# A change to a kernel

A Trainium2 kernel in Tile for eight cores. Each change is traced through the code before it is run; then its result is given, and at the end why.

## The inputs

From the reference program:

~~~python
kernel_name = 'mk_seq_postln_d1_jaxref_r4_9e5422'
~~~

The reference program's inputs, by name, type and shape, before any split over the cores:

~~~text
L0_attn_x: bfloat16 [4, 1024, 512]
L0_attn_Wq_sem: bfloat16 [512, 512]
L0_attn_Wk_sem: bfloat16 [512, 128]
L0_attn_Wq_geo: bfloat16 [512, 512]
L0_attn_Wk_geo: bfloat16 [512, 128]
L0_attn_Wv: bfloat16 [512, 256]
L0_attn_Wo: bfloat16 [1024, 512]
L0_attn_logit_scale: bfloat16 [16]
L0_ffn_SU_ug: bfloat16 [512]
L0_ffn_SU_dp: bfloat16 [2048]
L0_ffn_Wscale_ug: bfloat16 [4096]
L0_ffn_Wscale_dp: bfloat16 [512]
L0_ffn_W_up: bfloat16 [2048, 512]
L0_ffn_W_gate: bfloat16 [2048, 512]
L0_ffn_W_down: bfloat16 [512, 2048]
~~~

## The kernel

This version passes the check below.

~~~python
import numpy as np
import ml_dtypes
import concourse.bass as bass
import concourse.tile as tile
from concourse import mybir
from contextlib import ExitStack
F32 = mybir.dt.float32
BF = mybir.dt.bfloat16
ACT = mybir.ActivationFunctionType
ALU = mybir.AluOpType
AX = mybir.AxisListType
ALL8 = ("core_a", "core_b", "hbm")
NEG = -1.0e9
def input_shard_spec():
    return {
        "L0_attn_x": (("core_a", "core_b"), None, None),
        "L0_ffn_W_up": (ALL8, None),
        "L0_ffn_W_gate": (ALL8, None),
        "L0_ffn_W_down": (ALL8, None),
        "L0_ffn_Wscale_dp": (ALL8,),
    }
def _bf(a):
    return np.ascontiguousarray(np.asarray(a, np.float32).astype(ml_dtypes.bfloat16))
C_ID, C_H, C_HN, C_DS, C_M4, C_M8, C_M2, C_VM, C_END = 0, 128, 256, 384, 400, 404, 412, 414, 478
T_C, T_K, T_QR, T_M, T_LM, T_END = 0, 432, 560, 1584, 1632, 2144
def _tables():
    t = {}
    inv = 1.0 / 10000.0 ** (np.arange(0, 32, 2, dtype=np.float64) / 32)
    h1 = np.array([[1.0]])
    for _ in range(7):
        h1 = np.block([[h1, h1], [h1, -h1]])
    p = np.arange(128)
    c = np.zeros((128, C_END))
    c[:, C_ID : C_ID + 128] = np.eye(128)
    c[:, C_H : C_H + 128] = h1
    c[:, C_HN : C_HN + 128] = -h1
    c[p, C_DS + p % 16] = 1
    c[p, C_M4 + p // 32] = 1
    c[p, C_M8 + p // 16] = 1
    c[p, C_M2 + p // 64] = 1
    for j in range(8):
        c[p, C_VM + 8 * j + (2 * j + p // 64) % 8] = 1
    t["const"] = _bf(c)
    tri = np.where(p[None, :] <= p[:, None], 0.0, NEG)
    tb, ab = [], []
    for h in range(2):
        rem = [384 * h + 128 * j for j in range(3)] + [384 * (1 - h) + 128 * j for j in range(3)]
        loc = [768 + 128 * h, 768 + 128 * (1 - h)]
        m = np.zeros((128, T_END))
        cw = np.zeros((128, 6, 2, 33))
        for j, base in enumerate(rem):
            a = (base + p)[:, None] * inv[None, :]
            for b in range(2):
                sl = slice(64 * b, 64 * b + 64)
                cw[sl, j, b, 0:16] = np.cos(a[sl]) / 64
                cw[sl, j, b, 16:32] = np.sin(a[sl]) / 64
                cw[sl, j, b, 32] = 1 / 64
        m[:, 0:396] = cw.reshape(128, 396)
        m[:, 428] = 1 / 256
        k = []
        for base in loc:
            a = (base + p)[:, None] * inv[None, :]
            cc, ss = np.cos(a), np.sin(a)
            k.append(np.concatenate([cc, cc, -ss, ss], 1))
        m[:, T_K : T_K + 128] = np.stack(k, 1).reshape(128, 128)
        own = np.concatenate([384 * h + np.arange(384), loc[0] + p])
        ang = own[None, :] * inv[p % 16][:, None]
        m[:, T_QR : T_QR + 512] = np.cos(ang)
        m[:, T_QR + 512 : T_QR + 1024] = np.sin(ang)
        blk_end = np.concatenate([[s + 63, s + 127] for s in rem])
        a_ = np.ones((128, 4))
        b_ = np.zeros((128, 2))
        mk = np.zeros((128, 4, 12))
        for j, base in enumerate(rem[:3] + loc[:1]):
            pos = base + p
            mk[:, j] = np.where(blk_end[None, :] <= pos[:, None], 0.0, NEG)
            none = pos < 63
            a_[none, j] = 0.0
            if j == 0:
                b_[none] = [1 / 268.0, 256 / 268.0]
        m[:, T_M : T_M + 48] = mk.reshape(128, 48)
        m[:, T_LM : T_LM + 512] = np.concatenate([tri, np.full((128, 128), NEG if h == 0 else 0.0)] * 2, 1)
        tb.append(m)
        ab.append(np.concatenate([a_, b_], 1))
    t["tab"] = _bf(np.stack(tb))
    t["abtab"] = np.ascontiguousarray(np.stack(ab).astype(np.float32))
    return t
def kernel(tc, ins, outs):
    nc = tc.nc
    out = outs[0]
    tabs = {k: nc.inline_tensor(v, name="tb_" + k) for k, v in _tables().items()}
    V, S, G, PE, SY = nc.vector, nc.scalar, nc.gpsimd, nc.tensor, nc.sync
    pid = SY.partition_id()
    half = SY.snap(pid % 2)
    x_in = ins["L0_attn_x"]
    with ExitStack() as es:
        cst = es.enter_context(tc.sbuf_pool(name="cst", bufs=1))
        wk2 = es.enter_context(tc.sbuf_pool(name="wk2", bufs=2))
        ovp = es.enter_context(tc.sbuf_pool(name="ovp", bufs=1))
        psf = es.enter_context(tc.psum_pool(name="psf", bufs=5))
        psl = es.enter_context(tc.psum_pool(name="psl", bufs=3))
        def ps():
            return psf.tile([128, 512], F32, name="f")
        def pl_():
            return psl.tile([128, 512], F32, name="l")
        def pt():
            return ps()[:].bitcast(BF)
        def ptl():
            return pl_()[:].bitcast(BF)
        K = 1024
        OFF = dict(
            oall=0, oall3a=24 * K, oall3b=28 * K, wqs=0, qg=8 * K, ra=12 * K, rb=14 * K, wqG=16 * K, wT=20 * K, wkg=24 * K, wks=25 * K, wv=26 * K, z=28 * K,
            hB=32 * K, om=36 * K, kgs=36 * K, t1=37 * K, t2=38 * K, hb0=32 * K, hb1=36 * K, bf0=32 * K, bf1=36 * K,
            hA=40 * K, wus=44 * K, wgs=46 * K, selS=48 * K, selG=49 * K, selA=50 * K,
        )
        def sb(shape, dt, name):
            if name in OFF:
                return ovp.tile(shape, dt, name=name, offset=OFF[name])
            return cst.tile(shape, dt, name=name)
        ET = mybir.EngineType
        es.enter_context(tc.manual_schedule(engines={ET.PE, ET.DVE, ET.Activation, ET.Pool}))
        const = sb([128, C_END], BF, "const")
        wus = sb([128, 2, 512], BF, "wus")
        wgs = sb([128, 2, 512], BF, "wgs")
        vec = sb([128, 16], BF, "vec")
        xa = sb([128, 8, 512], BF, "xa")
        xv = x_in[0]
        wkg = sb([128, 4, 128], BF, "wkg")
        wks = sb([128, 4, 128], BF, "wks")
        wv = sb([128, 4, 256], BF, "wv")
        tab = sb([128, T_END], BF, "tab")
        wqs = sb([128, 2, 4, 512], BF, "wqs")
        lsb = sb([128, 16], BF, "lsb")
        wds = sb([64, 16, 128], BF, "wds")
        abtab = sb([128, 6], F32, "abtab")
        wo = sb([128, 8, 512], BF, "wo")
        wsc = ins["L0_ffn_Wscale_ug"]
        def ldx(dst, start, n):
            SY.dma_start(out=dst, in_=xv[bass.ds(start, n * 128), :].rearrange("(j p) d -> p j d", p=128))
        def ldt(a, b):
            SY.dma_start(out=tab[:, a:b], in_=tabs["tab"][bass.ds(half, 1), :, a:b].rearrange("a p n -> p (a n)"))
        gpid = G.partition_id()
        def ldw(dst, nm):
            SY.dma_start(out=dst, in_=ins[nm][:, :].rearrange("(p c) n -> p c n", c=4))
        S.dma_start(out=const[:], in_=tabs["const"][:, :])
        ldx(xa[:, 0:3, :], half * 384, 3)
        ldx(xa[:, 3:4, :], half * 128 + 768, 1)
        ldw(wqs[:, 0], "L0_attn_Wq_sem")
        G.dma_start(out=lsb[:], in_=ins["L0_attn_logit_scale"][:].partition_broadcast(128))
        ldt(0, T_QR)
        ldx(xa[:, 4:7, :], half * (-384) + 384, 3)
        ldx(xa[:, 7:8, :], half * (-128) + 896, 1)
        for u in range(2):
            G.dma_start(
                out=vec[:, 2 * u : 2 * u + 2], in_=wsc[bass.ds(gpid * 256 + 2048 * u, 256)].rearrange("(t p) -> p t", p=128)
            )
        G.dma_start(out=vec[:, 4:6], in_=ins["L0_ffn_SU_dp"][bass.ds(gpid * 256, 256)].rearrange("(t p) -> p t", p=128))
        G.dma_start(out=vec[:, 6:10], in_=ins["L0_ffn_SU_ug"][:].rearrange("(t p) -> p t", p=128))
        ldw(wqs[:, 1], "L0_attn_Wq_geo")
        ldt(T_QR, T_LM)
        ldw(wkg[:], "L0_attn_Wk_geo")
        ldw(wks[:], "L0_attn_Wk_sem")
        ldw(wv[:], "L0_attn_Wv")
        SY.dma_start(out=wus[:], in_=ins["L0_ffn_W_up"][:, :].rearrange("(t p) n -> p t n", p=128))
        SY.dma_start(out=wgs[:], in_=ins["L0_ffn_W_gate"][:, :].rearrange("(t p) n -> p t n", p=128))
        SY.dma_start(out=wo[:], in_=ins["L0_attn_Wo"][:, :].rearrange("(c p) n -> p c n", p=128))
        SY.dma_start(out=abtab[:], in_=tabs["abtab"][bass.ds(half, 1), :, :].rearrange("a p n -> p (a n)"))
        ldt(T_LM, T_END)
        SY.dma_start(out=wds[:].rearrange("p a n -> p (a n)"), in_=ins["L0_ffn_W_down"][:, :])
        G.dma_start(out=vec[0:64, 10:11], in_=ins["L0_ffn_Wscale_dp"][:].rearrange("(t p) -> p t", p=64))
        warm = sb([128, 1], F32, "warm")
        V.memset(warm[:], 0.0)
        S.activation(out=warm[:], in_=warm[:], func=ACT.Exp)
        wz = sb([128, 512], BF, "wz")
        V.memset(wz[:], 0.0)
        kT = sb([128, 4, 2, 256], BF, "kT")
        selA = sb([128, 4, 64], BF, "selA")
        selB = sb([128, 2, 8, 64], BF, "selB")
        V.memset(selA[:], 0.0)
        V.memset(selB[:], 0.0)
        V.memset(kT[:], 0.0)
        p = ps()
        for _ in range(11):
            PE.matmul(p[:], wz[:, 0:128], wz[:], start=True, stop=True)
        ident, hp, hn = (const[:, a : a + 128] for a in (C_ID, C_H, C_HN))
        hm4, hm8, hm2 = const[:, C_M4 : C_M4 + 4], const[:, C_M8 : C_M8 + 8], const[:, C_M2 : C_M2 + 2]
        wug = [sb([128, 8, 1024], BF, f"wug{s}") for s in range(2)]
        wd = sb([128, 8, 1024], BF, "wd")
        ces = ExitStack()
        cc = ces.enter_context(
            tc.collective(replica_groups=[list(range(8))], shared_outs=[wug[0][:], wug[1][:], wd[:]], sems=3)
        )
        selS = sb([128, 4, 4, 32], BF, "selS")
        idg = ident.rearrange("p (g d) -> p g d", g=4)
        G.tensor_copy(selS[:], idg.unsqueeze(2).to_broadcast([128, 4, 4, 32]))
        selG = sb([128, 2, 2, 2, 4, 16], BF, "selG")
        for ch in range(2):
            for s in range(2):
                src = idg[:, 2 * ch : 2 * ch + 2, 16 * s : 16 * s + 16]
                G.tensor_copy(selG[:, ch, s], src.unsqueeze(2).to_broadcast([128, 2, 4, 16]))
        G.tensor_copy(selA[:, :, 0:32], idg)
        for s in range(2):
            G.tensor_copy(selB[:, s, :, 32 + 16 * s : 48 + 16 * s], ident.rearrange("p (h d) -> p h d", h=8))
        lsc = sb([128, 16], F32, "lsc")
        S.activation(out=lsc[:], in_=lsb[:], func=ACT.Exp)
        V.tensor_scalar(out=lsc[:], in0=lsc[:], scalar1=float(1.0 / np.sqrt(32.0)), scalar2=None, op0=ALU.mult)
        def head_scale(mask, n, name):
            tmp = sb([128, 16 // n, n], F32, name + "t")
            V.tensor_tensor(
                out=tmp[:],
                in0=lsc[:].rearrange("p (a n) -> p a n", n=n),
                in1=mask.unsqueeze(1).to_broadcast([128, 16 // n, n]),
                op=ALU.mult,
            )
            r = sb([128, 16 // n], F32, name)
            V.tensor_reduce(out=r[:], in_=tmp[:], axis=AX.X, op=ALU.add)
            return r
        sc4, sc8 = head_scale(hm4, 4, "sc4"), head_scale(hm8, 8, "sc8")
        xT = sb([128, 4, 5, 128], BF, "xT")
        def xpose(slot, tl, eng):
            p = ptl() if slot > 2 else pt()
            for c in range(4):
                PE.transpose(p[:, 128 * c : 128 * c + 128], xa[:, tl, c::4], ident)
            src = p[:, 0:512].rearrange("p (c t) -> p c t", c=4)
            if eng is V:
                V.tensor_copy(xT[:, :, slot, :], src)
            else:
                S.copy(xT[:, :, slot, :], src)
        xpose(0, 0, V)
        xpose(1, 1, S)
        xpose(2, 2, V)
        xpose(3, 3, S)
        xo = xT[:, :, 0:4, :].rearrange("p c t n -> p c (t n)")
        qS = sb([128, 4, 512], BF, "qS")
        for g in range(4):
            p = ps()
            for c in range(4):
                PE.matmul(p[:], wqs[:, 0, c, 128 * g : 128 * g + 128], xo[:, c], start=(c == 0), stop=(c == 3))
            S.activation(out=qS[:, g, :], in_=p[:], func=ACT.Copy, scale=sc4[:, g : g + 1])
        wkx = sb([128, 4, 4, 2, 16], BF, "wkx")
        wkg5 = wkg[:].rearrange("p c (g s d) -> p c g s d", g=4, s=2)
        G.tensor_scalar(out=wkx[:, :, :, 0], in0=wkg5[:, :, :, 1], scalar1=-1.0, scalar2=None, op0=ALU.mult)
        G.tensor_copy(wkx[:, :, :, 1], wkg5[:, :, :, 0])
        z = sb([128, 4, 432], BF, "z")
        for c in range(4):
            p = ps()
            for j in range(6):
                tl = j if j < 3 else j + 1
                PE.matmul(p[:, 66 * j : 66 * j + 66], xa[:, tl, c::4], tab[:, 66 * j : 66 * j + 66], start=True, stop=True)
            PE.matmul(p[:, 396:432], xa[:, 3, c::4], tab[:, 396:432], start=True, stop=False)
            PE.matmul(p[:, 396:432], xa[:, 7, c::4], tab[:, 396:432], start=False, stop=True)
            S.copy(z[:, c], p[:, 0:432])
        zb = z[:, :, 0:396].rearrange("p c (n k) -> p c n k", k=33)
        def zmean(c, n):
            return z[:, c, 32 : 32 + 33 * (n - 1) + 1 : 33]
        wqG = sb([128, 4, 2, 2, 8, 16], BF, "wqG")
        for ch in range(2):
            for s in range(2):
                V.tensor_copy(
                    wqG[:, :, ch, s],
                    wqs[:, 1, :, 256 * ch : 256 * ch + 256].rearrange("p c (h s d) -> p s c h d", h=8, s=2)[:, s],
                )
        qg = sb([128, 2, 2, 512], BF, "qg")
        qr = sb([128, 2, 2, 512], BF, "qr")
        ra = sb([128, 2, 512], BF, "ra")
        rb = sb([128, 2, 512], BF, "rb")
        cosb, sinb = tab[:, T_QR : T_QR + 512], tab[:, T_QR + 512 : T_QR + 1024]
        def q_geo(ch, s):
            p = ps()
            for c in range(4):
                PE.matmul(p[:], wqG[:, c, ch, s].rearrange("p h d -> p (h d)"), xo[:, c], start=(c == 0), stop=(c == 3))
            S.activation(out=qg[:, s, ch, :], in_=p[:], func=ACT.Copy, scale=sc8[:, ch : ch + 1])
        def rope_a(ch):
            G.tensor_tensor(out=qr[:, 0, ch], in0=qg[:, 0, ch], in1=cosb, op=ALU.mult)
            V.tensor_tensor(out=qr[:, 1, ch], in0=qg[:, 0, ch], in1=sinb, op=ALU.mult)
            V.tensor_tensor(out=rb[:, ch], in0=qg[:, 1, ch], in1=cosb, op=ALU.mult)
            V.tensor_tensor(out=ra[:, ch], in0=qg[:, 1, ch], in1=sinb, op=ALU.mult)
        def rope_b(ch):
            V.tensor_tensor(out=qr[:, 1, ch], in0=qr[:, 1, ch], in1=rb[:, ch], op=ALU.add)
            V.tensor_tensor(out=qr[:, 0, ch], in0=qr[:, 0, ch], in1=ra[:, ch], op=ALU.subtract)
        wsu = sb([128, 2], F32, "wsu")
        V.tensor_tensor(out=wsu[:], in0=vec[:, 0:2], in1=vec[:, 4:6], op=ALU.mult)
        sug = sb([128, 4], F32, "sug")
        V.tensor_scalar(out=sug[:], in0=vec[:, 6:10], scalar1=float(512.0**-0.5), scalar2=None, op0=ALU.mult)
        diag = sb([128, 4, 128], BF, "diag")
        for t in range(2):
            V.tensor_scalar(out=diag[:, t], in0=ident, scalar1=wsu[:, t : t + 1], scalar2=None, op0=ALU.mult)
            V.tensor_scalar(out=diag[:, 2 + t], in0=ident, scalar1=vec[:, 2 + t : 3 + t], scalar2=None, op0=ALU.mult)
        wT = sb([128, 4, 2, 2, 128], BF, "wT")
        def w_transpose(c):
            p = ps()
            for s in range(2):
                for u in range(2):
                    r = 2 * s + u
                    PE.matmul(
                        p[:, 128 * r : 128 * r + 128], (wgs if u else wus)[:, s, 128 * c : 128 * c + 128], diag[:, 2 * u + s], start=True, stop=True
                    )
            S.copy(wT[:, c].rearrange("p s u n -> p (s u n)"), p[:])
        q_geo(0, 0)
        q_geo(0, 1)
        xpose(4, 7, S)
        rope_a(0)
        rope_b(0)
        q_geo(1, 0)
        q_geo(1, 1)
        for c in range(4):
            w_transpose(c)
        rope_a(1)
        pg = ps()
        pgv = pg[:, 0:192].rearrange("p (n f) -> p n f", f=16)
        for c in range(4):
            PE.matmul(pgv, wkg[:, c], zb[:, c, :, 0:16], start=(c == 0), stop=False)
        for c in range(4):
            PE.matmul(pgv, wkx[:, c].rearrange("p g s d -> p (g s d)"), zb[:, c, :, 16:32], start=False, stop=(c == 3))
        pm = ps()
        for c in range(4):
            PE.matmul(pm[:, 0:12], wks[:, c], zmean(c, 12), start=(c == 0), stop=(c == 3))
        for g in range(4):
            for c in range(4):
                for s in range(2):
                    PE.matmul(
                        pm[64 * s : 64 * s + 64, 16 + 16 * g : 16 + 16 * g + 13],
                        wv[:, c, 64 * g : 64 * g + 64],
                        zmean(c, 13),
                        start=False,
                        stop=(c == 3),
                        skip_group_check=True,
                    )
        gsel = sb([128, 12, 16], F32, "gsel")
        V.tensor_tensor(out=gsel[:], in0=pgv, in1=const[:, C_DS : C_DS + 16].unsqueeze(1).to_broadcast([128, 12, 16]), op=ALU.mult)
        kp = sb([128, 2, 12], BF, "kp")
        with nc.allow_low_precision(reason="bf16 keys"):
            V.tensor_reduce(out=kp[:, 1], in_=gsel[:], axis=AX.X, op=ALU.add)
        S.copy(kp[:, 0], pm[:, 0:12])
        rope_b(1)
        pr = ps()
        for g in range(4):
            o = pr[:, 12 * g : 12 * g + 12]
            PE.matmul(o, selS[:, g].rearrange("p h d -> p (h d)"), kp[:, 0], start=True, stop=True)
        for ch in range(2):
            for s in range(2):
                o = pr[:, 48 + 12 * (2 * ch + s) : 60 + 12 * (2 * ch + s)]
                PE.matmul(o, selG[:, ch, s].rearrange("p g h d -> p (g h d)"), kp[:, 1], start=True, stop=True)
        kbS = sb([128, 4, 4, 12], BF, "kbS")
        kbG = sb([128, 4, 8, 12], BF, "kbG")
        for kb, off, mask, n in ((kbS, 0, hm4, 4), (kbG, 48, hm8, 8)):
            V.tensor_tensor(
                out=kb[:],
                in0=pr[:, off : off + 48].rearrange("p (a n) -> p a n", a=4).unsqueeze(2).to_broadcast([128, 4, n, 12]),
                in1=mask.unsqueeze(1).unsqueeze(3).to_broadcast([128, 4, n, 12]),
                op=ALU.mult,
            )
        vbd = sb([128, 8, 8, 13], BF, "vbd")
        pvv = pm[:, 16:80].rearrange("p (g n) -> p g n", g=4)[:, :, 0:13]
        vm = const[:, C_VM : C_VM + 64].rearrange("p (j h) -> p j h", j=8)
        for jj in range(2):
            V.tensor_tensor(
                out=vbd[:].rearrange("p (g j) h n -> p j g h n", j=2)[:, jj],
                in0=pvv.unsqueeze(2).to_broadcast([128, 4, 8, 13]),
                in1=vm.rearrange("p (g j) h -> p j g h", j=2)[:, jj].unsqueeze(3).to_broadcast([128, 4, 8, 13]),
                op=ALU.mult,
            )
        def had_mm(s, co2):
            p = ps()
            for k in range(2):
                co = 2 * co2 + k
                for ci in range(4):
                    hm = hn if bin(ci & co).count("1") % 2 else hp
                    PE.matmul(
                        p[:, 256 * k : 256 * k + 256],
                        hm,
                        wT[:, ci, s].rearrange("p u n -> p (u n)"),
                        start=(ci == 0),
                        stop=(ci == 3),
                    )
            return p
        wugm = [sb([128, 4, 256], BF, f"wugm{s}") for s in range(2)]
        def had_evac(s, co2, p, eng):
            for k in range(2):
                co = 2 * co2 + k
                src = p[:, 256 * k : 256 * k + 256]
                if eng[k] is S:
                    S.activation(out=wugm[s][:, co, :], in_=src, func=ACT.Copy, scale=sug[:, co : co + 1])
                else:
                    V.tensor_scalar(out=wugm[s][:, co, :], in0=src, scalar1=sug[:, co : co + 1], scalar2=None, op0=ALU.mult)
        def had_send(s):
            cc.remote_dma_broadcast_einops(
                wug[s][:], wugm[s][:].rearrange("p c n -> p (c n)"), remote_sem=cc.sems[s], repeat="R p f -> S p R f"
            )
        qL = sb([128, 8, 128], BF, "qL")
        lqp = {}
        def local_q_mm(b):
            p = lqp[b] = pl_()
            for jj in range(4):
                j = 4 * b + jj
                o = p[:, 128 * jj : 128 * jj + 128]
                a = 2 * (j % 2)
                PE.matmul(o, selA[:, a : a + 2].rearrange("p s k -> p (s k)"), qS[:, j // 2, 384:512], start=True, stop=False)
                a = 2 * (j % 4)
                for s in range(2):
                    PE.matmul(o, selB[:, s, a : a + 2].rearrange("p s k -> p (s k)"), qr[:, s, j // 4, 384:512], start=False, stop=(s == 1))
        def local_q_evac(b):
            S.copy(qL[:, 4 * b : 4 * b + 4].rearrange("p j n -> p (j n)"), lqp[b][:])
        knA = sb([128, 8, 2, 64], BF, "knA")
        vn = sb([128, 2, 256], BF, "vn")
        kgs = sb([128, 2, 4, 32], F32, "kgs")
        t1 = sb([128, 2, 4, 32], F32, "t1")
        t2 = sb([128, 2, 4, 32], F32, "t2")
        def local_kv(between):
            pk, pv_ = pl_(), pl_()
            for i, slot in enumerate((3, 4)):
                for c in range(4):
                    PE.matmul(pk[:, 256 * i : 256 * i + 128], xT[:, c, slot, :], wkg[:, c], start=(c == 0), stop=(c == 3))
                for c in range(4):
                    PE.matmul(pk[:, 256 * i + 128 : 256 * i + 256], xT[:, c, slot, :], wks[:, c], start=(c == 0), stop=(c == 3))
            for i, slot in enumerate((3, 4)):
                for c in range(4):
                    PE.matmul(pv_[:, 256 * i : 256 * i + 256], xT[:, c, slot, :], wv[:, c], start=(c == 0), stop=(c == 3))
            pk4 = pk[:].rearrange("p (i k g d) -> p i k g d", i=2, k=2, g=4)
            kt = tab[:, T_K : T_K + 128].rearrange("p (i k d) -> p i k d", i=2, k=2)
            S.copy(kgs[:], pk4[:, :, 0])
            between()
            for i in range(2):
                S.copy(knA[:, 4 * i : 4 * i + 4, :, 0:32], pk4[:, i, 1].unsqueeze(2).to_broadcast([128, 4, 2, 32]))
            for i in range(2):
                G.tensor_tensor(out=t1[:, i], in0=kgs[:, i], in1=kt[:, i, 0].unsqueeze(1).to_broadcast([128, 4, 32]), op=ALU.mult)
                for s in range(2):
                    G.tensor_tensor(
                        out=t2[:, i, :, 16 * s : 16 * s + 16],
                        in0=kgs[:, i, :, 16 - 16 * s : 32 - 16 * s],
                        in1=kt[:, i, 1, 16 * s : 16 * s + 16].unsqueeze(1).to_broadcast([128, 4, 16]),
                        op=ALU.mult,
                    )
            G.tensor_tensor(
                out=knA[:, :, :, 32:64],
                in0=t1[:].rearrange("p i g d -> p (i g) d").unsqueeze(2).to_broadcast([128, 8, 2, 32]),
                in1=t2[:].rearrange("p i g d -> p (i g) d").unsqueeze(2).to_broadcast([128, 8, 2, 32]),
                op=ALU.add,
            )
            return pv_
        def local_kT():
            p = ptl()
            for i in range(2):
                for g in range(4):
                    PE.transpose(
                        p[:, g * 256 + i * 128 : g * 256 + i * 128 + 128],
                        knA[:, 4 * i + g].rearrange("p a b -> p (a b)"),
                        ident,
                    )
            for s in range(2):
                r = slice(64 * s, 64 * s + 64)
                V.tensor_copy(kT[r, :, s, :], p[r, :].rearrange("p (g n) -> p g n", g=4))
        def mexp(t):
            return tab[:, T_M + 12 * t : T_M + 12 * t + 12].unsqueeze(1).to_broadcast([128, 16, 12])
        x2 = sb([128, 4, 512], BF, "x2")
        x2T = sb([128, 4, 512], BF, "x2T")
        mhalf = sb([128, 1], F32, "mhalf")
        G.memset(mhalf[:], -0.5)
        def ln_stats(zz, sfx=""):
            st = wk2.tile([128, 6], F32, name="st" + sfx)
            V.bn_stats(st[:], zz)
            mv = wk2.tile([128, 2], F32, name="mv" + sfx)
            V.bn_aggr(mv[:], st[:])
            rs = wk2.tile([128, 1], F32, name="rs" + sfx)
            V.tensor_scalar(out=rs[:], in0=mv[:, 1:2], scalar1=1e-5, scalar2=None, op0=ALU.add)
            G.tensor_tensor(out=rs[:], in0=rs[:], in1=mhalf[:], op=ALU.pow)
            return mv, rs
        def ln_apply(dst, zz, mv, rs):
            V.tensor_scalar(out=dst, in0=zz, scalar1=mv[:, 0:1], scalar2=rs[:, 0:1], op0=ALU.subtract, op1=ALU.mult)
        def ln_apply_act(dst, zz, mv, rs):
            nb = wk2.tile([128, 1], F32, name="nb")
            V.scalar_tensor_tensor(out=nb[:], in0=mv[:, 0:1], scalar=-1.0, in1=rs[:], op0=ALU.mult, op1=ALU.mult)
            S.activation(out=dst, in_=zz, func=ACT.Identity, scale=rs[:, 0:1], bias=nb[:, 0:1])
        def x2_transpose(t, q, eng):
            for c in range(4):
                PE.transpose(q[:, 128 * c : 128 * c + 128], x2[:, t, 128 * c : 128 * c + 128], ident)
            src = q[:, 0:512].rearrange("p (c n) -> p c n", c=4)
            (eng.copy if eng is S else eng.tensor_copy)(x2T[:, :, 128 * t : 128 * t + 128], src)
        def pool_scores(o, t):
            r = slice(128 * t, 128 * t + 128)
            for g in range(4):
                PE.matmul(o[:, 48 * g : 48 * g + 48], qS[:, g, r], kbS[:, g].rearrange("p h n -> p (h n)"), start=(g == 0), stop=False, skip_group_check=True)
            for ch in range(2):
                for s in range(2):
                    PE.matmul(
                        o[:, 96 * ch : 96 * ch + 96],
                        qr[:, s, ch, r],
                        kbG[:, 2 * ch + s].rearrange("p h n -> p (h n)"),
                        start=False,
                        stop=False,
                        skip_group_check=True,
                    )
            PE.matmul(o.rearrange("p (h n) -> p h n", h=16), ident, mexp(t), start=False, stop=True, skip_group_check=True)
        def butterfly(cur, dst, st):
            iv = cur[:].rearrange("p (b two s) n -> p b two (s n)", two=2, s=st)
            ov = dst[:].rearrange("p (b two s) n -> p b two (s n)", two=2, s=st)
            G.tensor_tensor(out=ov[:, :, 0], in0=iv[:, :, 0], in1=iv[:, :, 1], op=ALU.add)
            G.tensor_tensor(out=ov[:, :, 1], in0=iv[:, :, 0], in1=iv[:, :, 1], op=ALU.subtract)
        smR = sb([128, 48, 12], F32, "smR")
        mxR = sb([128, 48], F32, "mxR")
        suR = sb([128, 48], F32, "suR")
        ppR = sb([128, 48, 13], BF, "ppR")
        G.memset(ppR[:, 16:48, 12:13], 0.0)
        pTR = sb([104, 6, 128], BF, "pTR")
        smL = sb([128, 16, 12], F32, "smL")
        nm = sb([128, 16], F32, "nm")
        lmask = tab[:, T_LM : T_LM + 512]
        pl = sb([128, 16, 256], BF, "pl")
        lsum = sb([128, 16], F32, "lsum")
        lp = {}
        def pair_mm(hg):
            p = lp[hg] = pl_()
            PE.matmul(p[:], qL[:, hg], kT[:, hg // 2].rearrange("p s n -> p (s n)"), start=True, stop=False)
            PE.matmul(p[:], ident, lmask, start=False, stop=True)
        def pair_max(hg):
            ml = wk2.tile([128, 2], F32, name="ml")
            V.tensor_reduce(out=ml[:], in_=lp[hg][:].rearrange("p (h n) -> p h n", h=2), axis=AX.X, op=ALU.max, negate=True)
            r = slice(2 * hg, 2 * hg + 2)
            V.tensor_tensor(out=nm[:, r], in0=nm[:, r], in1=ml[:], op=ALU.min)
        def pair_exp(hg):
            for s in range(2):
                h = 2 * hg + s
                S.activation(
                    out=pl[:, h, :], in_=lp[hg][:, 256 * s : 256 * s + 256], func=ACT.Exp, bias=nm[:, h : h + 1], accum_out=lsum[:, h : h + 1]
                )
        sdp = sb([64, 1], F32, "sdp")
        V.tensor_scalar(out=sdp[:], in0=vec[0:64, 10:11], scalar1=float(2048.0**-0.5), scalar2=None, op0=ALU.mult)
        ddp = sb([64, 64], BF, "ddp")
        V.tensor_scalar(out=ddp[:], in0=const[0:64, C_ID : C_ID + 64], scalar1=sdp[:, 0:1], scalar2=None, op0=ALU.mult)
        G.tensor_copy(ppR[:, 0:16, 12:13], abtab[:, 5:6].unsqueeze(1).to_broadcast([128, 16, 1]))
        ppL = sb([128, 16, 13], BF, "ppL")
        G.memset(ppL[:, :, 12:13], 0.0)
        hA = sb([128, 16, 384], BF, "hA")
        hB = sb([128, 16, 128], BF, "hB")
        order = [2 * r + s for s in range(2) for r in range(8)]
        def wsl(m, u, c):
            o = 256 * c + 128 * u
            return wug[m % 2][:, m // 2, o : o + 128]
        up = {}
        def up_mm(m):
            pgt, pu = up[m] = ps(), ps()
            for dstp, u in ((pgt, 1), (pu, 0)):
                for c in range(4):
                    PE.matmul(dstp[:, 0:384], wsl(m, u, c), x2T[:, c, 0:384], start=(c == 0), stop=(c == 3))
        def up_act(m):
            pgt, pu = up[m]
            sg = wk2.tile([128, 384], BF, name="sg")
            S.activation(out=sg[:], in_=pgt[:, 0:384], func=ACT.Silu)
            V.tensor_tensor(out=hA[:, m, :], in0=pu[:, 0:384], in1=sg[:], op=ALU.mult)
        sgt = {}
        def up_tanh_act(m):
            sg = sgt[m] = wk2.tile([128, 384], BF, name="sg")
            S.activation(out=sg[:], in_=up[m][0][:, 0:384], func=ACT.Tanh, scale=0.5)
        def up_tanh_dve(m):
            pgt, pu = up[m]
            sg = sgt[m]
            V.scalar_tensor_tensor(out=sg[:], in0=sg[:], scalar=1.0, in1=pgt[:, 0:384], op0=ALU.add, op1=ALU.mult)
            V.scalar_tensor_tensor(out=hA[:, m, :], in0=pu[:, 0:384], scalar=0.5, in1=sg[:], op0=ALU.mult, op1=ALU.mult)
        h0 = had_mm(0, 0)
        had_evac(0, 0, h0, (S, S))
        pA, pB = ps(), ps()
        pool_scores(pA[:, 0:192], 0)
        pool_scores(pA[:, 192:384], 1)
        pool_scores(pB[:, 0:192], 2)
        groups = ((pA, 0, 32), (pB, 32, 16))
        h0 = had_mm(0, 1)
        for p, a, n in groups:
            v = p[:, 0 : 12 * n].rearrange("p (h n) -> p h n", n=12)
            V.tensor_reduce(out=mxR[:, a : a + n], in_=v, axis=AX.X, op=ALU.max)
            V.tensor_tensor(out=smR[:, a : a + n], in0=v, in1=mxR[:, a : a + n].unsqueeze(2).to_broadcast([128, n, 12]), op=ALU.subtract)
            S.activation(out=smR[:, a : a + n], in_=smR[:, a : a + n], func=ACT.Exp)
            if a == 0:
                had_evac(0, 1, h0, (S, S))
        had_send(0)
        vwo = sb([104, 2, 512], BF, "vwo")
        for a in range(2):
            p = ps()
            for j in range(4):
                PE.matmul(p[0:104, :], vbd[:, 4 * a + j].rearrange("p h n -> p (h n)"), wo[:, 4 * a + j, :], start=(j == 0), stop=(j == 3))
            S.copy(vwo[:, a, :], p[0:104, :])
        qt = pt()
        pos = [ps(), ps(), ps()]
        PE.matmul(pos[0][:], ident, xa[:, 0, :], start=True, stop=False)
        for gi, (_, a, n) in enumerate(groups):
            r = slice(a, a + n)
            k0, k1 = a // 8, (a + n) // 8
            V.tensor_reduce(out=suR[:, r], in_=smR[:, r], axis=AX.X, op=ALU.add)
            V.reciprocal(suR[:, r], suR[:, r])
            V.tensor_tensor(out=ppR[:, r, 0:12], in0=smR[:, r], in1=suR[:, r].unsqueeze(2).to_broadcast([128, n, 12]), op=ALU.mult)
            if a == 0:
                V.tensor_scalar(
                    out=ppR[:, 0:16, 0:12], in0=ppR[:, 0:16, 0:12], scalar1=abtab[:, 0:1], scalar2=abtab[:, 4:5], op0=ALU.mult, op1=ALU.add
                )
            for k in range(k0, k1):
                PE.transpose(qt[0:104, 128 * k : 128 * k + 128], ppR[:, 8 * k : 8 * k + 8].rearrange("p h n -> p (h n)"), ident)
            (V.tensor_copy if gi else S.copy)(pTR[:, k0:k1].rearrange("p a n -> p (a n)"), qt[0:104, 128 * k0 : 128 * k1])
            if gi == 0:
                PE.matmul(pos[1][:], ident, xa[:, 1, :], start=True, stop=False)
                PE.matmul(pos[2][:], ident, xa[:, 2, :], start=True, stop=False)
        for t in range(3):
            for a in range(2):
                PE.matmul(pos[t][:], pTR[:, 2 * t + a, :], vwo[:, a, :], start=False, stop=(a == 1))
        hb0 = sb([128, 4, 256], F32, "hb0")
        hb1 = sb([128, 4, 256], F32, "hb1")
        def had1(a):
            p = pl_()
            for k in range(2):
                PE.matmul(p[:, 256 * k : 256 * k + 256], hp, wT[:, 2 * a + k, 1].rearrange("p u n -> p (u n)"), start=True, stop=True)
            S.copy(hb0[:, 2 * a : 2 * a + 2, :].rearrange("p a n -> p (a n)"), p[:])
        ms = [ln_stats(pos[0][:], "0"), ln_stats(pos[1][:], "1")]
        ln_apply_act(x2[:, 0, :], pos[0][:], *ms[0])
        ms.append(ln_stats(pos[2][:], "2"))
        pvl = local_kv(lambda: ln_apply_act(x2[:, 1, :], pos[1][:], *ms[1]))
        local_q_mm(0)
        x2_transpose(0, pt(), S)
        ln_apply(x2[:, 2, :], pos[2][:], *ms[2])
        x2_transpose(1, pt(), S)
        S.copy(vn[:].rearrange("p i n -> p (i n)"), pvl[:])
        local_q_evac(0)
        x2_transpose(2, pt(), V)
        had1(0)
        cc.wait_inc(cc.sems[0], 16, acquire=[wug[0][:]])
        aT = sb([128, 8, 128], BF, "aT")
        wdT = sb([128, 16, 64], BF, "wdT")
        bf0 = sb([128, 16, 64], F32, "bf0")
        bf1 = sb([128, 16, 64], F32, "bf1")
        wdm = sb([128, 16, 64], BF, "wdm")
        def wd_transpose(a):
            p = pl_()
            for m in range(8):
                PE.matmul(p[:, 64 * m : 64 * m + 64], wds[:, 8 * a + m, :], ddp[:], start=True, stop=True)
            V.tensor_copy(wdT[:, 8 * a : 8 * a + 8, :].rearrange("p a n -> p (a n)"), p[:])
        def wd_hadamard(a):
            p = pl_()
            PE.matmul(p[:], hp, wdT[:, 8 * a : 8 * a + 8, :].rearrange("p a n -> p (a n)"), start=True, stop=True)
            S.copy(bf0[:, 8 * a : 8 * a + 8, :].rearrange("p a n -> p (a n)"), p[:])
        def wd_butterflies():
            butterfly(bf0, bf1, 1)
            butterfly(bf1, bf0, 2)
            butterfly(bf0, bf1, 4)
            butterfly(bf1, wdm, 8)
            cc.remote_dma_broadcast_einops(
                wd[:], wdm[:].rearrange("p c n -> p (c n)"), remote_sem=cc.sems[2], repeat="R p f -> S p R f"
            )
        def wug1_send():
            for co in range(4):
                S.activation(out=wugm[1][:, co, :], in_=hb0[:, co, :], func=ACT.Copy, scale=sug[:, co : co + 1])
            had_send(1)
        side = {
            2: wug1_send,
            3: lambda: wd_transpose(0),
            4: lambda: wd_transpose(1),
            5: lambda: wd_hadamard(0),
            6: lambda: (wd_hadamard(1), wd_butterflies()),
        }
        exL = sb([128, 16, 12], F32, "exL")
        up_mm(order[0])
        had1(1)
        butterfly(hb0, hb1, 1)
        butterfly(hb1, hb0, 2)
        up_tanh_act(order[0])
        local_q_mm(1)
        local_q_evac(1)
        local_kT()
        pL = pl_()
        pool_scores(pL[:, 0:192], 3)
        vL = pL[:, 0:192].rearrange("p (h n) -> p h n", n=12)
        S.copy(smL[:], vL)
        up_tanh_dve(order[0])
        V.tensor_reduce(out=nm[:], in_=vL, axis=AX.X, op=ALU.max, negate=True)
        up_mm(order[1])
        pair_mm(0)
        for k in range(1, 9):
            j = k - 1
            up_tanh_act(order[k])
            pair_max(j)
            if j == 7:
                V.tensor_tensor(out=smL[:], in0=smL[:], in1=nm[:].unsqueeze(2).to_broadcast([128, 16, 12]), op=ALU.add)
            up_tanh_dve(order[k])
            pair_exp(j)
            if j == 7:
                S.activation(out=exL[:], in_=smL[:], func=ACT.Exp)
                break
            if k == 7:
                cc.wait_inc(cc.sems[1], 16, acquire=[wug[1][:]])
            up_mm(order[k + 1])
            pair_mm(j + 1)
            if k in side:
                side[k]()
        su = sb([128, 16], F32, "su")
        V.tensor_reduce(out=su[:], in_=exL[:], axis=AX.X, op=ALU.add)
        V.tensor_tensor(out=su[:], in0=su[:], in1=lsum[:], op=ALU.add)
        ri = sb([128, 16], F32, "ri")
        V.reciprocal(ri[:], su[:])
        def pooled_probs():
            V.tensor_tensor(out=ppL[:, :, 0:12], in0=exL[:], in1=ri[:].unsqueeze(2).to_broadcast([128, 16, 12]), op=ALU.mult)
        def norm(g):
            for h in range(4 * g, 4 * g + 4):
                V.tensor_scalar(out=pl[:, h, :], in0=pl[:, h, :], scalar1=ri[:, h : h + 1], scalar2=None, op0=ALU.mult)
        plTs = {}
        def ptrans(g):
            q = ptl()
            qv = q[:].rearrange("p (h i n) -> p h i n", h=4, i=2)
            for h in range(4):
                for i in range(2):
                    PE.transpose(qv[:, h, i], pl[:, 4 * g + h, 128 * i : 128 * i + 128], ident)
            plTs[g] = plT = wk2.tile([128, 4, 2, 128], BF, name="plT")
            (S.copy if g % 2 else V.tensor_copy)(plT[:].rearrange("p h i n -> p (h i n)"), q[:])
        def pvmul(g):
            pa = pl_()
            for s in range(2):
                for i in range(2):
                    PE.matmul(
                        pa[64 * s : 64 * s + 64, 0:256],
                        vn[:, i, 64 * g : 64 * g + 64],
                        plTs[g][:].rearrange("p (a s) i n -> p s i a n", s=2)[:, s, i],
                        start=(i == 0),
                        stop=(i == 1),
                    )
            (V.tensor_copy if g % 2 else S.copy)(aT[:, 2 * g : 2 * g + 2, :].rearrange("p a n -> p (a n)"), pa[:, 0:256])
        pTL = sb([104, 2, 128], BF, "pTL")
        loc = {}
        def ppl_trans():
            q = ptl()
            for a in range(2):
                PE.transpose(q[0:104, 128 * a : 128 * a + 128], ppL[:, 8 * a : 8 * a + 8].rearrange("p h n -> p (h n)"), ident)
            V.tensor_copy(pTL[:].rearrange("p a n -> p (a n)"), q[0:104, 0:256])
        def out_proj():
            p = loc["p"] = pl_()
            PE.matmul(p[:], ident, xa[:, 3, :], start=True, stop=False)
            for a in range(2):
                PE.matmul(p[:], pTL[:, a, :], vwo[:, a, :], start=False, stop=False)
            for j in range(8):
                PE.matmul(p[:], aT[:, j, :], wo[:, j, :], start=False, stop=(j == 7))
        def local_ln():
            mv, rs = ln_stats(loc["p"][:], "3")
            ln_apply(x2[:, 3, :], loc["p"][:], mv, rs)
        steps = {
            11: (lambda: ptrans(0),),
            12: (lambda: pvmul(0), lambda: ptrans(1)),
            13: (lambda: pvmul(1), lambda: ptrans(2)),
            14: (lambda: pvmul(2), lambda: ptrans(3)),
            15: (lambda: pvmul(3), ppl_trans),
        }
        for k in range(9, 16):
            up_mm(order[k])
            for f in steps.get(k, ()):
                f()
            up_act(order[k])
            if k < 13:
                norm(k - 9)
            if k == 13:
                pooled_probs()
        cc.wait_inc(cc.sems[2], 16, acquire=[wd[:]])
        ces.close()
        om = sb([128, 4, 512], BF, "om")
        oall = sb([128, 3, 8, 512], BF, "oall")
        oall3a = sb([128, 8, 256], BF, "oall3a")
        oall3b = sb([128, 8, 256], BF, "oall3b")
        c2 = es.enter_context(
            tc.collective(replica_groups=[list(range(8))], shared_outs=[oall[:, t] for t in range(3)] + [oall3a[:], oall3b[:]], sems=5)
        )
        def up_b():
            for b in range(4):
                pgt, pu = ps(), ps()
                ms = order[4 * b : 4 * b + 4]
                for dstp, u in ((pgt, 1), (pu, 0)):
                    for k, m in enumerate(ms):
                        for c in range(4):
                            PE.matmul(dstp[:, 128 * k : 128 * k + 128], wsl(m, u, c), x2T[:, c, 384:512], start=(c == 0), stop=(c == 3))
                sg = wk2.tile([128, 512], BF, name="sgB")
                S.activation(out=sg[:], in_=pgt[:], func=ACT.Silu)
                V.tensor_tensor(
                    out=hB[:, ms[0] : ms[0] + 7 : 2, :],
                    in0=pu[:].rearrange("p (k n) -> p k n", k=4),
                    in1=sg[:].rearrange("p (k n) -> p k n", k=4),
                    op=ALU.mult,
                )
        def send(t):
            n = 2 if t == 3 else 1
            w = 512 // n
            ov = out[:, :, :]
            for f in range(n):
                dst = oall[:, t] if t < 3 else (oall3a, oall3b)[f][:]
                c2.remote_dma_broadcast_einops(dst, om[:, t, w * f : w * f + w], remote_sem=c2.sems[t + f], repeat="R p f -> S p R f")
                c2.wait_inc(c2.sems[t + f], 16, acquire=[dst])
                for h in range(2):
                    base = 384 * h + 128 * t if t < 3 else 768 + 128 * h
                    src = dst.rearrange("p (b h) d -> p h b d", h=2)[:, h]
                    SY.dma_start(out=ov[:, base : base + 128, w * f : w * f + w].rearrange("b p d -> p b d"), in_=src)
        def down(t):
            p = pl_()
            for k, m in enumerate(order):
                PE.matmul(
                    p[:].rearrange("p (r o) -> p r o", r=8),
                    hA[:, m, 128 * t : 128 * t + 128],
                    wd[:, :, 64 * m : 64 * m + 64],
                    start=(k == 0),
                    stop=(k == 15),
                )
            zz = wk2.tile([128, 512], F32, name="zz")
            V.tensor_tensor(out=zz[:], in0=p[:], in1=x2[:, t, :], op=ALU.add)
            mv, rs = ln_stats(zz[:], "o")
            ln_apply(om[:, t, :], zz[:], mv, rs)
            send(t)
        def down_last():
            st = sb([128, 2, 6], F32, "stL")
            hs = []
            for f in range(2):
                p = pl_()
                hs.append(p)
                PE.matmul(p[:, 0:256], ident, x2[:, 3, 256 * f : 256 * f + 256], start=True, stop=False)
                for k, m in enumerate(order):
                    PE.matmul(
                        p[:, 0:256].rearrange("p (r o) -> p r o", r=4),
                        hB[:, m, :],
                        wd[:, 4 * f : 4 * f + 4, 64 * m : 64 * m + 64],
                        start=False,
                        stop=(k == 15),
                    )
                V.bn_stats(st[:, f], p[:, 0:256])
            mv = sb([128, 2], F32, "mvL")
            V.bn_aggr(mv[:], st[:])
            rs = sb([128, 1], F32, "rsL")
            V.tensor_scalar(out=rs[:], in0=mv[:, 1:2], scalar1=1e-5, scalar2=None, op0=ALU.add)
            G.tensor_tensor(out=rs[:], in0=rs[:], in1=mhalf[:], op=ALU.pow)
            ln_apply_act(om[:, 3, 256:512], hs[1][:, 0:256], mv, rs)
            ln_apply(om[:, 3, 0:256], hs[0][:, 0:256], mv, rs)
            send(3)
        down(0)
        out_proj()
        local_ln()
        down(1)
        x2_transpose(3, pt(), V)
        down(2)
        up_b()
        down_last()
~~~

## The check

Each version is built for the chip and then run in the instruction-level simulator with its race detector on. The run must end, and the outputs must be finite and agree with the reference within bounds. A version can fail by a data race, a semaphore race, a deadlock, NaN or inf, wrong values, a read of memory that it has not written, or a refusal by the build. The simulator fills memory that was never written with NaN and refuses most reads of bytes that still belong to an earlier tile. Tile gives a tile its slot at its first write; tiles of one tag take their slots in the order in which the code first writes them, while other ready work may be reordered; a deadlock over slots is found when the kernel is built.

## Change 1, to the kernel above

~~~diff
--- before.py
+++ after.py
@@ -510,7 +510,9 @@
         lp = {}
         def pair_mm(hg):
             p = lp[hg] = pl_()
-            PE.matmul(p[:], qL[:, hg], kT[:, hg // 2].rearrange("p s n -> p (s n)"), start=True, stop=False)
+            for s in range(2):
+                r = slice(64 * s, 64 * s + 64)
+                PE.matmul(p[:, 256 * s : 256 * s + 256], qL[r, hg], kT[r, hg // 2, s], start=True, stop=False)
             PE.matmul(p[:], ident, lmask, start=False, stop=True)
         def pair_max(hg):
             ml = wk2.tile([128, 2], F32, name="ml")
@@ -607,13 +609,26 @@
             for k in range(2):
                 PE.matmul(p[:, 256 * k : 256 * k + 256], hp, wT[:, 2 * a + k, 1].rearrange("p u n -> p (u n)"), start=True, stop=True)
             S.copy(hb0[:, 2 * a : 2 * a + 2, :].rearrange("p a n -> p (a n)"), p[:])
-        ms = [ln_stats(pos[0][:], "0"), ln_stats(pos[1][:], "1")]
-        ln_apply_act(x2[:, 0, :], pos[0][:], *ms[0])
-        ms.append(ln_stats(pos[2][:], "2"))
-        pvl = local_kv(lambda: ln_apply_act(x2[:, 1, :], pos[1][:], *ms[1]))
+        mv0, rs0 = ln_stats(pos[0][:], "0")
+        mvP = sb([128, 2, 2], F32, "mvP")
+        rsP = sb([128, 2], F32, "rsP")
+        nbP = sb([128, 1], F32, "nbP")
+        sts = []
+        for t in (1, 2):
+            st = wk2.tile([128, 6], F32, name=f"st{t}")
+            V.bn_stats(st[:], pos[t][:])
+            sts.append(st)
+            if t == 1:
+                ln_apply_act(x2[:, 0, :], pos[0][:], mv0, rs0)
+        for i in range(2):
+            V.bn_aggr(mvP[:, i], sts[i][:])
+        V.tensor_scalar(out=rsP[:], in0=mvP[:, :, 1], scalar1=1e-5, scalar2=None, op0=ALU.add)
+        G.tensor_tensor(out=rsP[:], in0=rsP[:], in1=mhalf[:].to_broadcast([128, 2]), op=ALU.pow)
+        V.scalar_tensor_tensor(out=nbP[:], in0=mvP[:, 0, 0:1], scalar=-1.0, in1=rsP[:, 0:1], op0=ALU.mult, op1=ALU.mult)
+        pvl = local_kv(lambda: S.activation(out=x2[:, 1, :], in_=pos[1][:], func=ACT.Identity, scale=rsP[:, 0:1], bias=nbP[:, 0:1]))
         local_q_mm(0)
         x2_transpose(0, pt(), S)
-        ln_apply(x2[:, 2, :], pos[2][:], *ms[2])
+        ln_apply(x2[:, 2, :], pos[2][:], mvP[:, 1], rsP[:, 1:2])
         x2_transpose(1, pt(), S)
         S.copy(vn[:].rearrange("p i n -> p (i n)"), pvl[:])
         local_q_evac(0)
~~~

### Trace

1. Hunks in order.
 - `pair_mm(hg)`: one 128-row matmul into `p[:]` (one bank, 512 fp32) becomes two 64-row matmuls. Rows `r` are 0-63 for columns 0:256 and 64-127 for columns 256:512, both `start=True, stop=False`. The `ident`/`lmask` matmul with `start=False, stop=True` stays.
 - LN statistics: `ln_stats` for tiles 1 and 2 becomes tags `st1`, `st2` in `wk2` plus `mvP` [128,2,2], `rsP` [128,2] and `nbP` [128,1] in `cst`. There is one add and one `pow` for both tiles.
 - `local_kv`'s callback and the `x2[:, 2]` apply read the new names.

2. Mathematics of `pair_mm`. `V.memset(kT[:], 0.0)` and the copy `V.tensor_copy(kT[r, :, s, :], p[r, :]...)` fill only rows 64s..64s+63 of slice `s`. The old product over 128 rows therefore equals the product over 64 rows. `kT[r, hg // 2, s]` is [64, 256] and `qL[r, hg]` is [64, 128], so the output is [128, 256]. Shapes agree, and both operands start at partition 0 or at partition 64. The dropped rows were zeros, so the intended scores are unchanged.

3. Question: do two `start=True` matmuls in one bank leave the state that the third needs? Take `hg=0`, all bits in any state.
 - s=0: clears the bits of the whole 2 KiB bank on all four quadrants (M=128), writes columns 0:256 and sets their bits.
 - s=1: `start=True` again, same bank, same four quadrants. The Trainium skill's PSUM page states that the first-matmul flag clears the entire bank on the quadrants written, not only the output's columns. Bits of 0:256 go to 0 with data kept; columns 256:512 are written and their bits set.
 - `PE.matmul(p[:], ident, lmask, start=False, stop=True)`: columns 256:512 have bits set, so score + mask. Columns 0:256 have bits clear, so the mask overwrites the score.
 Head `2*hg` is left with only `lmask` (0 or -1e9); head `2*hg+1` is right.

4. Trips. `pair_mm(0)` runs before the loop, and `pair_mm(j + 1)` for k=1..7 makes `hg` 1..7. Each draws an `l` slot and repeats the same three instructions. The middle trip (hg=4) and the last (hg=7) behave alike: all eight even heads lose q·k. TensorE matmuls run in program order, so no schedule restores the bits. The result is certain.

5. Following the values. `pair_max` reduces `lp[hg]` per head with `negate=True`. For even heads the local maximum is 0 when any key is allowed, and the diagonal always is, since `tri` has 0 there. `nm` is the minimum with the pooled part's negated maximum, so `pair_exp` sees arguments at most 0. `Exp` of -1e9 gives 0, and `lsum` is finite. `su` adds the pooled `exL` and stays positive, so `V.reciprocal(ri[:], su[:])` is finite. No NaN follows; even heads get uniform local weights in place of softmax ones.

6. Reach of the error. `norm`, `ptrans` and `pvmul` carry `pl` into `aT`, `out_proj` adds it through `wo`, and `local_ln` and `down_last` send it out as tile 3: rows 768 + 128h, a quarter of each output. The check's bound is not printed, but half the heads lose the local attention scores there.

7. Second question on the same lines: different row tiles into one bank. The s=0 matmul sits at rows 0-63 and s=1 at rows 64-127, adjacent on the queue, both into the same bank × all quadrants. The skill's PSUM page says such writes can collide when simultaneous, and that software must keep them apart. Queue order between two TensorE instructions does not settle this across row tiles, and no wait appears between the lines. On the chip this is a genuine conflict; whether the simulator's detector models row tiles inside TensorE is not shown by the printed lines.

8. Third question: the group check. The passing code puts `skip_group_check=True` where a `start=False` output does not match an opened group, as in `pool_scores`. Here the third matmul spans two opened groups and no skip is given. The check's rule is not printed, so a refusal is possible but not established.

9. Statistics hunk, writers before readers. `sts[0]` and `sts[1]` have separate tags. `bn_aggr` writes `mvP[:, 0]` and `mvP[:, 1]`, [128,2] each; `mvP[:, :, 1]` is the pair of variances, [128,2]. `rsP` gets +1e-5, then `pow` with `mhalf` broadcast along the free dimension; `mhalf` was set earlier by `G.memset(mhalf[:], -0.5)`. All G operands are SBUF. `nbP` = -mean·rs of tile 1, matching `ln_apply_act`. Tile 2 uses `mvP[:, 1]` and `rsP[:, 1:2]`, which `ln_apply` slices to mean and rs. Values match the old ones.

10. Order for hunk two. VectorE runs statistics 0, `bn_stats` of 1, `nb` for tile 0 (needing Pool's first `pow`), `bn_stats` of 2, aggregates, add; Pool then does `pow`; VectorE then does `nbP`. Each wait points to an earlier instruction, so no cycle forms. The callback runs after `S.copy(kgs[:], ...)`, whose matmuls need no `x2`. `ms` is later only a local in `up_b`, so no stale name remains. Growth is a few dozen bytes per partition against removed `mv`/`rs` tags.

11. Weighing: the statistics hunk is sound. In `pair_mm` the second `start=True` erases the first half's bits on every schedule, so even heads' local scores are overwritten by the mask, finite and wrong. The row-tile conflict and a group-check refusal are the rivals, both resting on tool behaviour not printed. The forecast is wrong values.

Verdict before the run: it gives wrong values (chance of passing: 5 in 100).

### Result

The version failed with a data race.

~~~text
concourse.bass_interp.WorkerRaceCondition: Worker process crashed during simulation: 1 (exit code 1), 2 (exit code 1), 3 (exit code 1), 4 (exit code 1), 5 (exit code 1), 6 (exit code 1), 7 (exit code 1), 8 (exit code 1)
Worker 1 raised bass_rust.PsumBankConflict: PSUM bank conflict (core 0): PE WRITE(l_754) and the earlier PE WRITE(l_754) both use PSUM bank 7, partitions 0-31, and nothing orders them: the earlier instruction is PE instruction #654 and engine PE is only synchronized with PE instructions through #618. PSUM collision: two Tensor Engine matmuls from different row tiles (stationary operands at SBUF partitions 0 and 64, tiling mode 64x128) write the same PSUM bank quadrant (partitions 0-127 and 0-127) without ordering. The PE array runs different row tiles of one tiling mode concurrently; on trn2 t [cut]
Prior Instruction I-755 :  PE Matmult wait:S[Activation_88]>=44 out=[dt.float32@l_754_set:[[512, 128], [1, 256]]] in=[dt.bfloat16@kT_158_set:[[2048, 64], [1, 256]], dt.bfloat16@qL_451_set:[[1024, 64], [1, 128]]] start_tensor_calc=True stop_tensor_calc=False tile_size=(64, 128) tile_position=(0, 0) ldweights=False  update:S[PE_88]++1 layer=timed_kernel
Current Instruction I-756 :  PE Matmult wait:S[DVE_88]>=66 out=[dt.float32@l_754_set+256:[[512, 128], [1, 256]]] in=[dt.bfloat16@kT_158_set+131328:[[2048, 64], [1, 256]], dt.bfloat16@qL_451_set+65536:[[1024, 64], [1, 128]]] start_tensor_calc=True stop_tensor_calc=False tile_size=(64, 128) tile_position=(64, 0) ldweights=False  update:S[PE_88]++1 layer=timed_kernel
Prior Instruction Traceback:
File "kernel.py", line 687, in kernel
pair_mm(0)
File "kernel.py", line 515, in pair_mm
PE.matmul(p[:, 256 * s : 256 * s + 256], qL[r, hg], kT[r, hg // 2, s], start=True, stop=False)
~~~

## Trying a fix

Step 7: I-755 (`qL_451`, partition 0) and I-756 (partition 64) write `l_754`, bank 7; PE's synchronization reaches #618, not #654. The message is cut after "on trn2 t". Each row tile needs its own PSUM tile, which also cures step 3's fault; reordering would rest on unprinted rules.

~~~diff
--- before.py
+++ after.py
@@ -510,12 +510,14 @@
         lp = {}
         def pair_mm(hg):
-            p = lp[hg] = pl_()
+            lp[hg] = pl_(), pl_()
             for s in range(2):
                 r = slice(64 * s, 64 * s + 64)
-                PE.matmul(p[:, 256 * s : 256 * s + 256], qL[r, hg], kT[r, hg // 2, s], start=True, stop=False)
-            PE.matmul(p[:], ident, lmask, start=False, stop=True)
+                PE.matmul(lp[hg][s][:, 0:256], qL[r, hg], kT[r, hg // 2, s], start=True, stop=False)
+            for s in range(2):
+                PE.matmul(lp[hg][s][:, 0:256], ident, lmask[:, 256 * s : 256 * s + 256], start=False, stop=True)
         def pair_max(hg):
             ml = wk2.tile([128, 2], F32, name="ml")
-            V.tensor_reduce(out=ml[:], in_=lp[hg][:].rearrange("p (h n) -> p h n", h=2), axis=AX.X, op=ALU.max, negate=True)
+            for s in range(2):
+                V.tensor_reduce(out=ml[:, s : s + 1], in_=lp[hg][s][:, 0:256], axis=AX.X, op=ALU.max, negate=True)
             r = slice(2 * hg, 2 * hg + 2)
             V.tensor_tensor(out=nm[:, r], in0=nm[:, r], in1=ml[:], op=ALU.min)
@@ -524,5 +526,5 @@
                 h = 2 * hg + s
                 S.activation(
-                    out=pl[:, h, :], in_=lp[hg][:, 256 * s : 256 * s + 256], func=ACT.Exp, bias=nm[:, h : h + 1], accum_out=lsum[:, h : h + 1]
+                    out=pl[:, h, :], in_=lp[hg][s][:, 0:256], func=ACT.Exp, bias=nm[:, h : h + 1], accum_out=lsum[:, h : h + 1]
                 )
         sdp = sb([64, 1], F32, "sdp")
~~~

Two live `l` tiles never share a bank, so the row tiles no longer meet, and each score group has its own bits when its mask adds. PSUM stays at 5 + 3 banks. A pair holds two slots and a side tile the third; `pair_exp(j)` precedes `pair_mm(j + 1)`, so no slot cycle appears. The remaining risk is a rule against a 64-row matmul followed by the 128-row mask matmul in one bank; the message speaks only of one tiling mode. Chance of passing: 85 in 100.

The patched version passed the check.

The pass confirms that a PSUM tile per row tile removes the conflict; it was not run on a chip. The patch cures the fault and keeps the 64-row split. It gives up slack in the `l` ring: a pair takes two of three slots, half of each bank unused, with a second mask matmul and a second reduction. The unpatched run stopped before the mask matmul, so it did not test step 3's bit arithmetic, and no run tested the statistics hunk alone. The printed code shows no second place with this slip.

## Why change 1 failed

What decides is that different row tiles of one tiling mode must not write one bank quadrant at the same time, and that software must order them; the message says so, and so does the Trainium skill's PSUM page. The kernel before the change used all 128 rows in one matmul, a single row tile. The fault is real on the chip: that page reports error 1004 for such writes at four or more fp32 columns, and here there are 256.

The trace in hindsight. Step 7 saw the exact conflict, then left it open: "whether the simulator's detector models row tiles inside TensorE is not shown". It was assumed that a certain wrong value outranks it. But the check names a race detector as on, this one stopped the run in `pair_mm(0)`, and values can be compared only after a run has ended. Step 7 had already found that no wait stands between the two adjacent matmuls, so a race was the failure to forecast first.

Step 11 repeated the error by calling the conflict a rival resting on unprinted tool behaviour. Step 4's "TensorE matmuls run in program order" holds for their starts and completions, but the step overlooked that matmuls of different row tiles overlap in time. Its certainty about every schedule, which step 11 repeats, was too strong. The bit arithmetic of step 3 stands by the skill page for matmuls that do not overlap, but the wrong values it predicts were never reached in a run, and the patched version removes their cause together with the race. Step 8's possible group-check refusal was not reported before the race stopped the run.

To carry over. When a matmul is split by contraction rows into different row tiles of one tiling mode, here with operands at partitions 0 and 64, check that the pieces share no PSUM bank quadrant or have a wait or an explicit drain between them; TensorE queue order does not order different row tiles of one tiling mode, and such a race is met before any value comparison.
